# A change to a kernel

A Trainium2 kernel in raw Bass. Each change is traced through the code before it is run; then its result is given, and at the end why.

## The inputs

The reference program's inputs, by name, type and shape:

~~~text
x: float32 [32, 128, 128]
cond_1024: float32 [32, 128]
fside_Bx1x1024x16_0: float32 [32, 1, 128, 16]
itok_B_14_1018: int32 [32]
L0_cond_W_f: float32 [128, 128]
L0_cond_b_f: float32 [128]
L0_cond_W_i: float32 [128, 128]
L0_cond_b_i: float32 [128]
L0_cond_W_h: float32 [128, 128]
L0_cond_b_h: float32 [128]
L1_cond_W_router: float32 [8, 256]
L1_cond_router_bias: float32 [8]
L1_cond_s_w1: float32 [2, 256, 128]
L1_cond_s_w3: float32 [2, 256, 128]
L1_cond_s_w2: float32 [2, 128, 256]
L1_cond_r_w1: float32 [8, 128, 128]
L1_cond_r_w2: float32 [8, 128, 128]
L2_cond_W: float32 [128, 128]
L2_cond_fc_bias: float32 [128]
~~~

## The kernel

This version passes the check below.

~~~python
import concourse.bass as bass
from concourse import mybir
from contextlib import ExitStack
B, S, D = 32, 128, 128
R = 16
E = 8
SHARED = 2
GB = 4
N = GB * S
GROUPS = B // GB
PAD = S + 1
EPS = 1e-8
KEEP = 0.8
BIG = 3.0e38
SU = SHARED * 2
NH = 6
WF, WI, WH = 0, 1, 2
W1, W3, WR = 0, SU, 2 * SU
UPS = 2 * SU + E
X_CHUNKS = ((0, 1), (1, 2), (2, 3), (3, GROUPS))
COND, BIASES, ROUTER, ROUTE_BIAS, INDEX, RANK = 0, B, B + 4, B + 4 + 2 * E, B + 4 + 3 * E, B + 6 + 3 * E
SMALL = RANK + E
GATE_STEPS = 23
SETUP_STEPS = 8
def build(nc, xT, small_in, vT, uD, itok, gatesT, s1T, s3T, s2T, r1T, r2T, wlT, c_eye, outT):
    F32, F32R, I32 = mybir.dt.float32, mybir.dt.float32r, mybir.dt.int32
    ALU, ACT, AX = mybir.AluOpType, mybir.ActivationFunctionType, mybir.AxisListType
    gate_dram = nc.dram_tensor("gate_dram", [GROUPS, E, N], F32, kind="Internal").ap()
    with ExitStack() as ctx:
        def sb(name, shape, dt=F32):
            return ctx.enter_context(nc.sbuf_tensor(name, shape, dt))
        def sem(name):
            return ctx.enter_context(nc.semaphore(name))
        w_gate = sb("w_gate", [128, 3, 128])
        w_raw = sb("w_raw", [128, UPS, 128])
        w_hi = sb("w_hi", [128, UPS, 128], F32R)
        w_lo = sb("w_lo", [128, UPS, 128], F32R)
        w_down = sb("w_down", [128, SU + E, 128])
        w_lin = sb("w_lin", [128, 128])
        small = sb("small", [128, SMALL])
        wr_raw = small[:, ROUTER:ROUTER + 2 * E].rearrange("p (h e) -> p h e", h=2)
        cond = small[:, COND:COND + B]
        biases = small[:, BIASES:BIASES + 4]
        route_bias = small[:, ROUTE_BIAS:ROUTE_BIAS + E]
        rank = small[:, RANK:RANK + E]
        index = small[:, INDEX:INDEX + 2]
        cond_weight = sb("cond_weight", [128, B, E])
        eye = sb("eye", [128, 128])
        eps_col = sb("eps_col", [128, 1])
        ones = sb("ones", [128, 128])
        scan_mask = sb("scan_mask", [128, GB * PAD])
        tok_i = sb("tok_i", [128, B], I32)
        tok_f = sb("tok_f", [128, B])
        keep = sb("keep", [128, B])
        all_zero = sb("all_zero", [128, B])
        hit_a = sb("hit_a", [128, B])
        hit_b = sb("hit_b", [128, B])
        gain = sb("gain", [128, B])
        bias2 = sb("bias2", [128, B])
        route_cond = sb("route_cond", [128, B * E])
        x_all = sb("x_all", [128, B * S])
        forget = sb("forget", [128, N])
        inp = sb("inp", [128, N])
        gate_sum = sb("gate_sum", [128, N])
        log_sum = sb("log_sum", [128, N])
        inv_sum = sb("inv_sum", [128, N])
        forget_norm = sb("forget_norm", [128, N])
        inp_cand = sb("inp_cand", [128, N])
        new_info = sb("new_info", [128, N])
        log_ret = sb("log_ret", [128, GB * PAD])
        log_cum = sb("log_cum", [128, GB * PAD])
        scaling = sb("scaling", [128, N])
        retained = sb("retained", [128, N])
        scaled = sb("scaled", [128, GB * PAD])
        scaled_cum = sb("scaled_cum", [128, GB * PAD])
        hidden = sb("hidden", [128, N])
        x1 = [sb(f"x1_{p}", [128, N]) for p in range(2)]
        x1_hi = [sb(f"x1_hi{p}", [128, N], F32R) for p in range(2)]
        x1_lo = [sb(f"x1_lo{p}", [128, N], F32R) for p in range(2)]
        logits = sb("logits", [128, GB * E])
        score = sb("score", [128, GB * E])
        t8 = {n: sb(n, [128, GB, E]) for n in
              ("biased", "top1", "ranked1", "one1", "rest", "top2", "ranked2", "one2", "chosen", "kept", "even",
               "gate_a")}
        t1 = {n: sb(n, [128, GB]) for n in
              ("max1", "first1", "max2", "first2", "denom", "denom_eps", "inv_denom", "valid", "gain_valid",
               "fallback")}
        gate_pad = sb("gate_pad", [128, 128])
        gate_T = sb("gate_T", [GB * E, 128])
        gates = [sb(f"gates{p}", [128, E * N]) for p in range(2)]
        silu = [sb(f"silu{p}", [128, N]) for p in range(2)]
        h_shared = sb("h_shared", [128, SU, N])
        h_gated = [sb(f"h_gated{p}", [128, N]) for p in range(NH)]
        x2 = sb("x2", [128, N])
        v_in = [sb(f"v_in{p}", [128, 128]) for p in range(2)]
        u_in = [sb(f"u_in{p}", [128, N]) for p in range(2)]
        w_eff = [sb(f"w_eff{p}", [128, N]) for p in range(2)]
        x3 = sb("x3", [128, N])
        out_sb = sb("out_sb", [128, N])
        bank = [ctx.enter_context(nc.psum_tensor(f"bank{i}", [128, N], F32)) for i in range(8)]
        ACC, ROUTE, LINEAR = bank[5], bank[6], bank[7]
        LOWRANK = bank[0]
        PAIRS = ((bank[1], bank[2]), (bank[3], bank[4]), (bank[0], bank[1]), (bank[2], bank[3]))
        GATE_BANKS = (bank[4], bank[0], bank[1])
        UP = (bank[2], bank[3], bank[4], bank[0], bank[1], bank[2], bank[3], bank[4])
        wg_loaded, small_loaded, consts_loaded = sem("wg_loaded"), sem("small_loaded"), sem("consts_loaded")
        s1_loaded, s3_loaded, r1_loaded = sem("s1_loaded"), sem("s3_loaded"), sem("r1_loaded")
        down_loaded = sem("down_loaded")
        x_loaded = [sem(f"x{c}_loaded") for c in range(len(X_CHUNKS))]
        v_loaded = [sem(f"v_loaded{p}") for p in range(2)]
        u_loaded = [sem(f"u_loaded{p}") for p in range(2)]
        gate_stored = sem("gate_stored")
        gates_loaded = [[sem(f"gates_loaded{p}{h}") for h in range(2)] for p in range(2)]
        out_stored = sem("out_stored")
        pool_ready, pads_ready = sem("pool_ready"), sem("pads_ready")
        keep_ready, kept_counted = sem("keep_ready"), sem("kept_counted")
        setup_step, cond_routed, route_cond_ready = sem("setup_step"), sem("cond_routed"), sem("route_cond_ready")
        shared_split, routed_split = sem("shared_split"), sem("routed_split")
        gates_mm = sem("gates_mm")
        forget_ready, inp_ready, inp_cand_ready = sem("forget_ready"), sem("inp_ready"), sem("inp_cand_ready")
        gate_sum_ready, log_sum_ready, inv_sum_ready = sem("gate_sum_ready"), sem("log_sum_ready"), sem("inv_sum_ready")
        forget_norm_ready, new_info_ready = sem("forget_norm_ready"), sem("new_info_ready")
        log_ret_ready, log_cum_ready = sem("log_ret_ready"), sem("log_cum_ready")
        scaling_ready, retained_ready = sem("scaling_ready"), sem("retained_ready")
        scaled_ready, scaled_cum_ready, hidden_ready = sem("scaled_ready"), sem("scaled_cum_ready"), sem("hidden_ready")
        x1_ready, x1_hi_ready, x1_lo_ready = sem("x1_ready"), sem("x1_hi_ready"), sem("x1_lo_ready")
        route_mm, logits_ready, score_ready = sem("route_mm"), sem("logits_ready"), sem("score_ready")
        gate_step, gates_T_mm, gates_T_ready = sem("gate_step"), sem("gates_T_mm"), sem("gates_T_ready")
        shared_mm, silu_ready, h_shared_ready = sem("shared_mm"), sem("silu_ready"), sem("h_shared_ready")
        expert_mm, gelu_ready, h_gated_ready, down_mm = sem("expert_mm"), sem("gelu_ready"), sem("h_gated_ready"), sem("down_mm")
        x2_ready = sem("x2_ready")
        lowrank_mm, w_eff_ready, linear_mm = sem("lowrank_mm"), sem("w_eff_ready"), sem("linear_mm")
        act2_ready, x3_ready, out_ready = sem("act2_ready"), sem("x3_ready"), sem("out_ready")
        block = ctx.enter_context(nc.Block())
        def cols(g):
            return slice(g * N, (g + 1) * N)
        def seq(t):
            return t[:].rearrange("p (b s) -> p b s", b=GB)
        @block.sync
        def _(sp):
            def load_x(c):
                a, b = X_CHUNKS[c]
                sp.dma_start(x_all[:, a * N:b * N], xT[:, a * N:b * N]).then_inc(x_loaded[c], 16)
            def load_lowrank(g):
                if g >= 2:
                    sp.wait_ge(lowrank_mm, g - 1)
                sp.dma_start(v_in[g % 2][0:GB * R], vT[:, g * D:(g + 1) * D]).then_inc(v_loaded[g % 2], 16)
                sp.dma_start(u_in[g % 2][0:GB * R], uD[:, cols(g)]).then_inc(u_loaded[g % 2], 16)
            def spread_gates(g):
                sp.wait_ge(gates_T_ready, g + 1)
                sp.dma_start(gate_dram[g].rearrange("e (b t) -> b e t", b=GB), gate_T[:]).then_inc(gate_stored, 16)
                sp.wait_ge(gate_stored, 16 * (g + 1))
                if g >= 2:
                    sp.wait_ge(h_gated_ready, E * (g - 1))
                for h in range(2):
                    half = gate_dram[g, h * E // 2:(h + 1) * E // 2].rearrange("e t -> (e t)")
                    sp.dma_start(gates[g % 2][:, h * E * N // 2:(h + 1) * E * N // 2],
                                 half.partition_broadcast(128)).then_inc(gates_loaded[g % 2][h], 16)
            def store(g):
                sp.wait_ge(out_ready, g + 1)
                sp.dma_start(outT[:, cols(g)], out_sb[:]).then_inc(out_stored, 16)
            load_x(0)
            load_x(1)
            sp.dma_start(w_raw[:, W1:W3, :], s1T).then_inc(s1_loaded, 16)
            sp.dma_start(w_raw[:, W3:WR, :], s3T).then_inc(s3_loaded, 16)
            sp.wait_ge(pool_ready, 3)
            load_lowrank(0)
            sp.dma_start(w_lin[:], wlT).then_inc(consts_loaded, 16)
            sp.dma_start(w_raw[:, WR:UPS, :], r1T).then_inc(r1_loaded, 16)
            sp.dma_start(eye[:], c_eye).then_inc(consts_loaded, 16)
            sp.dma_start(w_down[:, 0:SU], s2T).then_inc(down_loaded, 16)
            sp.dma_start(w_down[:, SU:], r2T).then_inc(down_loaded, 16)
            load_x(2)
            load_lowrank(1)
            load_x(3)
            spread_gates(0)
            load_lowrank(2)
            spread_gates(1)
            for g in range(2, GROUPS):
                store(g - 2)
                if g + 1 < GROUPS:
                    load_lowrank(g + 1)
                spread_gates(g)
            store(GROUPS - 2)
            store(GROUPS - 1)
            sp.wait_ge(out_stored, 16 * GROUPS)
        @block.scalar
        def _(act):
            def load_table(name):
                nc.scalar.preload_act_table_set(name)
            def sigmoids(g):
                act.wait_ge(gates_mm, 3 * g + 1)
                if g >= 1:
                    act.wait_ge(forget_norm_ready, g)
                nc.scalar.activation(forget[:], GATE_BANKS[0][:], ACT.Sigmoid, bias=biases[:, 0:1])\
                    .then_inc(forget_ready, 1)
                act.wait_ge(gates_mm, 3 * g + 2)
                if g >= 1:
                    act.wait_ge(inp_cand_ready, g)
                nc.scalar.activation(inp[:], GATE_BANKS[1][:], ACT.Sigmoid, bias=biases[:, 1:2]).then_inc(inp_ready, 1)
            def inverses(g):
                act.wait_ge(gate_sum_ready, g + 1)
                nc.scalar.activation(log_sum[:], gate_sum[:], ACT.Ln, bias=eps_col[:, 0:1]).then_inc(log_sum_ready, 1)
                act.wait_ge(log_sum_ready, g + 1)
                if g >= 1:
                    act.wait_ge(new_info_ready, g)
                nc.scalar.activation(inv_sum[:], log_sum[:], ACT.Exp, scale=-1.0).then_inc(inv_sum_ready, 1)
            def retentions(g):
                act.wait_ge(forget_norm_ready, g + 1)
                nc.scalar.activation(seq(log_ret)[:, :, 1:PAD], seq(forget_norm), ACT.Ln, bias=eps_col[:, 0:1])\
                    .then_inc(log_ret_ready, 1)
            def scalings(g):
                act.wait_ge(log_cum_ready, g + 1)
                if g >= 1:
                    act.wait_ge(scaled_ready, g)
                for j in range(GB):
                    last = nc.scalar.activation(scaling[:, j * S:(j + 1) * S], log_cum[:, j * PAD:j * PAD + S], ACT.Exp,
                                                scale=-1.0, bias=log_cum[:, j * PAD + S:(j + 1) * PAD])
                last.then_inc(scaling_ready, 1)
                if g >= 1:
                    act.wait_ge(hidden_ready, g)
                nc.scalar.activation(seq(retained), seq(log_cum)[:, :, 1:PAD], ACT.Exp).then_inc(retained_ready, 1)
            def scores(g):
                act.wait_ge(logits_ready, g + 1)
                nc.scalar.activation(score[:], logits[:], ACT.Sigmoid).then_inc(score_ready, 1)
            def split_x1(g):
                act.wait_ge(x1_ready, g + 1)
                nc.scalar.activation(x1_hi[g % 2][:], x1[g % 2][:], ACT.Copy).then_inc(x1_hi_ready, 1)
            def silus(g):
                for s in range(SU):
                    k = SU * g + s
                    act.wait_ge(shared_mm, k + 1)
                    if k >= 2:
                        act.wait_ge(h_shared_ready, k - 1)
                    nc.scalar.activation(silu[s % 2][:], PAIRS[s][0][:], ACT.Silu).then_inc(silu_ready, 1)
            def gelu(g, e):
                act.wait_ge(expert_mm, E * g + e + 1)
                nc.scalar.activation(UP[e][:], UP[e][:], ACT.Gelu).then_inc(gelu_ready, 1)
            def linear(g):
                act.wait_ge(linear_mm, g + 1)
                if g == 0:
                    act.wait_ge(setup_step, SETUP_STEPS)
                for j in range(GB):
                    last = nc.scalar.activation(LINEAR[:, j * S:(j + 1) * S], LINEAR[:, j * S:(j + 1) * S], ACT.Gelu,
                                                bias=bias2[:, GB * g + j:GB * g + j + 1])
                last.then_inc(act2_ready, 1)
            def output(g):
                act.wait_ge(x3_ready, g + 1)
                if g >= 1:
                    act.wait_ge(out_stored, 16 * g)
                for j in range(GB):
                    last = nc.scalar.activation(out_sb[:, j * S:(j + 1) * S], x3[:, j * S:(j + 1) * S], ACT.Copy,
                                                scale=gain[:, GB * g + j:GB * g + j + 1])
                last.then_inc(out_ready, 1)
            load_table("sigmoid_and_others")
            act.dma_start(w_gate[:], gatesT).then_inc(wg_loaded, 16)
            act.dma_start(small[:], small_in).then_inc(small_loaded, 16)
            act.dma_start(tok_i[:], itok.partition_broadcast(128)).then_inc(small_loaded, 16)
            act.wait_ge(small_loaded, 32)
            act.wait_ge(pads_ready, 4)
            sigmoids(0)
            load_table("natural_log_exp_and_others")
            inverses(0)
            retentions(0)
            scalings(0)
            load_table("sigmoid_and_others")
            sigmoids(1)
            scores(0)
            for g in range(GROUPS):
                nxt = g + 1 < GROUPS
                if g == 1:
                    load_table("sigmoid_and_others")
                    scores(1)
                if g >= 1 and nxt:
                    load_table("natural_log_exp_and_others")
                    inverses(g + 1)
                    if g >= 2:
                        output(g - 2)
                    retentions(g + 1)
                    scalings(g + 1)
                elif g >= 2:
                    output(g - 2)
                load_table("silu_and_others")
                silus(g)
                if g == 0:
                    load_table("natural_log_exp_and_others")
                    inverses(1)
                    retentions(1)
                    scalings(1)
                elif nxt:
                    split_x1(g + 1)
                if nxt:
                    load_table("sigmoid_and_others")
                    if g >= 1:
                        scores(g + 1)
                    if g + 2 < GROUPS:
                        sigmoids(g + 2)
                load_table("gelu_and_others")
                for e in range(E):
                    gelu(g, e)
                    if e == 1 and g >= 1:
                        linear(g - 1)
                    if e == 3 and g == 0:
                        split_x1(1)
            output(GROUPS - 2)
            linear(GROUPS - 1)
            output(GROUPS - 1)
        @block.gpsimd
        def _(pool):
            nc.gpsimd.memset(ones[:], 1.0).then_inc(pool_ready, 1)
            for p in range(2):
                nc.gpsimd.memset(v_in[p][:], 0.0)
                last = nc.gpsimd.memset(u_in[p][:], 0.0)
                last.then_inc(pool_ready, 1)
            nc.gpsimd.memset(gate_pad[:], 0.0).then_inc(pool_ready, 1)
            def new_infos(g):
                pool.wait_ge(inv_sum_ready, g + 1)
                pool.wait_ge(inp_cand_ready, g + 1)
                nc.gpsimd.tensor_tensor(new_info[:], inp_cand[:], inv_sum[:], ALU.mult).then_inc(new_info_ready, 1)
            def scale(g):
                pool.wait_ge(scaling_ready, g + 1)
                pool.wait_ge(new_info_ready, g + 1)
                pool.wait_ge(scaled_cum_ready, g)
                nc.gpsimd.tensor_tensor(seq(scaled)[:, :, 1:PAD], seq(scaling), seq(new_info), ALU.mult)\
                    .then_inc(scaled_ready, 1)
            def split_x1(g):
                pool.wait_ge(x1_hi_ready, g + 1)
                nc.gpsimd.tensor_tensor(x1_lo[g % 2][:], x1[g % 2][:], x1_hi[g % 2][:].bitcast(F32), ALU.subtract)\
                    .then_inc(x1_lo_ready, 1)
            def gate_total(g):
                pool.wait_ge(forget_ready, g + 1)
                pool.wait_ge(inp_ready, g + 1)
                pool.wait_ge(log_sum_ready, g)
                nc.gpsimd.tensor_tensor(gate_sum[:], forget[:], inp[:], ALU.add).then_inc(gate_sum_ready, 1)
            gate_total(1)
            for g in range(GROUPS - 1):
                new_infos(g + 1)
                scale(g + 1)
                split_x1(g + 1)
                if g + 2 < GROUPS:
                    gate_total(g + 2)
        @block.vector
        def _(dve):
            tt = nc.vector.tensor_tensor
            def normalize(g):
                dve.wait_ge(inv_sum_ready, g + 1)
                if g >= 1:
                    dve.wait_ge(log_ret_ready, g)
                tt(forget_norm[:], forget[:], inv_sum[:], ALU.mult).then_inc(forget_norm_ready, 1)
            def retention(g):
                dve.wait_ge(log_ret_ready, g + 1)
                if g >= 1:
                    dve.wait_ge(retained_ready, g)
                nc.vector.tensor_tensor_scan(log_cum[:], scan_mask[:], log_ret[:], 0.0, ALU.mult, ALU.add)\
                    .then_inc(log_cum_ready, 1)
            def scaled_sum(g):
                dve.wait_ge(scaled_ready, g + 1)
                nc.vector.tensor_tensor_scan(scaled_cum[:], scan_mask[:], scaled[:], 0.0, ALU.mult, ALU.add)\
                    .then_inc(scaled_cum_ready, 1)
            def hidden_state(g):
                dve.wait_ge(scaled_cum_ready, g + 1)
                dve.wait_ge(retained_ready, g + 1)
                for j in range(GB):
                    last = nc.vector.scalar_tensor_tensor(
                        hidden[:, j * S:(j + 1) * S], retained[:, j * S:(j + 1) * S], cond[:, GB * g + j:GB * g + j + 1],
                        scaled_cum[:, j * PAD + 1:(j + 1) * PAD], ALU.mult, ALU.add)
                last.then_inc(hidden_ready, 1)
            def residual1(g):
                dve.wait_ge(hidden_ready, g + 1)
                tt(x1[g % 2][:], hidden[:], x_all[:, cols(g)], ALU.add).then_inc(x1_ready, 1)
            def candidates(g):
                dve.wait_ge(gates_mm, 3 * g + 3)
                dve.wait_ge(inp_ready, g + 1)
                if g >= 1:
                    dve.wait_ge(new_info_ready, g)
                nc.vector.scalar_tensor_tensor(inp_cand[:], GATE_BANKS[2][:], biases[:, 2:3], inp[:], ALU.add, ALU.mult)\
                    .then_inc(inp_cand_ready, 1)
            def route_logits(g):
                dve.wait_ge(route_mm, g + 1)
                if g >= 1:
                    dve.wait_ge(score_ready, g)
                tt(logits[:], ROUTE[:, 0:GB * E], route_cond[:, g * GB * E:(g + 1) * GB * E], ALU.add)\
                    .then_inc(logits_ready, 1)
            sc = score[:].rearrange("p (b e) -> p b e", b=GB)
            gate_out = gate_pad[:, 0:GB * E].rearrange("p (b e) -> p b e", b=GB)
            def wide(t):
                return t[:].unsqueeze(2).to_broadcast([128, GB, E])
            def per_expert(t):
                return t.unsqueeze(1).to_broadcast([128, GB, E])
            def gate_link(g, done):
                def link(ins, wait=True):
                    nonlocal done
                    ins.then_inc(gate_step, 1)
                    done += 1
                    if wait:
                        dve.wait_ge(gate_step, GATE_STEPS * g + done)
                return link
            def mark_top(link, a, src):
                link(nc.vector.tensor_reduce(t1["max" + a][:], t8[src][:], AX.X, ALU.max))
                link(tt(t8["top" + a][:], t8[src][:], wide(t1["max" + a]), ALU.is_equal))
            def mark_first(link, a):
                link(tt(t8["ranked" + a][:], t8["top" + a][:], per_expert(rank), ALU.mult))
                link(nc.vector.tensor_reduce(t1["first" + a][:], t8["ranked" + a][:], AX.X, ALU.max))
                link(tt(t8["one" + a][:], t8["ranked" + a][:], wide(t1["first" + a]), ALU.is_equal))
            def top_first(g):
                link = gate_link(g, 0)
                dve.wait_ge(score_ready, g + 1)
                if g >= 1:
                    dve.wait_ge(gates_T_mm, g)
                link(tt(t8["biased"][:], sc, per_expert(route_bias), ALU.add))
                mark_top(link, "1", "biased")
            def one_first(g):
                mark_first(gate_link(g, 3), "1")
            def top_second(g):
                link = gate_link(g, 6)
                link(nc.vector.scalar_tensor_tensor(t8["rest"][:], t8["one1"][:], -BIG, t8["biased"][:],
                                                    ALU.mult, ALU.add))
                mark_top(link, "2", "rest")
            def one_second(g):
                mark_first(gate_link(g, 9), "2")
            def chosen_sum(g):
                link = gate_link(g, 12)
                link(tt(t8["chosen"][:], t8["one1"][:], t8["one2"][:], ALU.add))
                link(tt(t8["kept"][:], t8["chosen"][:], sc, ALU.mult))
                link(nc.vector.tensor_reduce(t1["denom"][:], t8["kept"][:], AX.X, ALU.add))
            def chosen_inverse(g):
                link = gate_link(g, 15)
                link(nc.vector.tensor_scalar(t1["denom_eps"][:], t1["denom"][:], 1e-9, None, ALU.add), wait=False)
                link(nc.vector.tensor_scalar(t1["valid"][:], t1["denom"][:], 1e-9, None, ALU.is_gt))
                link(nc.vector.reciprocal(t1["inv_denom"][:], t1["denom_eps"][:]), wait=False)
                link(nc.vector.tensor_scalar(t1["fallback"][:], t1["valid"][:], -0.5, 0.5, ALU.mult, ALU.add))
            def chosen_gates(g):
                link = gate_link(g, 19)
                link(tt(t1["gain_valid"][:], t1["inv_denom"][:], t1["valid"][:], ALU.mult), wait=False)
                link(tt(t8["even"][:], t8["chosen"][:], wide(t1["fallback"]), ALU.mult))
                link(tt(t8["gate_a"][:], t8["kept"][:], wide(t1["gain_valid"]), ALU.mult))
                link(tt(gate_out, t8["gate_a"][:], t8["even"][:], ALU.add), wait=False)
            def gates_out(g):
                dve.wait_ge(gates_T_mm, g + 1)
                if g >= 1:
                    dve.wait_ge(gate_stored, 16 * g)
                nc.vector.tensor_copy(gate_T[:], ROUTE[0:GB * E, 128:256]).then_inc(gates_T_ready, 1)
            def shared(g, s):
                k = SU * g + s
                dve.wait_ge(silu_ready, k + 1)
                nc.vector.scalar_tensor_tensor(h_shared[:, s, :], silu[s % 2][:], 1.0 / SHARED, PAIRS[s][1][:],
                                               ALU.mult, ALU.mult).then_inc(h_shared_ready, 1)
            def expert(g, e):
                k = E * g + e
                dve.wait_ge(gelu_ready, k + 1)
                if e % (E // 2) == 0:
                    dve.wait_ge(gates_loaded[g % 2][e // (E // 2)], 16 * (g // 2 + 1))
                if k >= NH:
                    dve.wait_ge(down_mm, k - NH + 1)
                tt(h_gated[k % NH][:], UP[e][:], gates[g % 2][:, e * N:(e + 1) * N], ALU.mult).then_inc(h_gated_ready, 1)
            def residual2(g):
                dve.wait_ge(down_mm, E * (g + 1))
                if g >= 1:
                    dve.wait_ge(linear_mm, g)
                nc.vector.scalar_tensor_tensor(x2[:], ACC[:], 1.0 / 4, x1[g % 2][:], ALU.mult, ALU.add)\
                    .then_inc(x2_ready, 1)
            def effective(g):
                dve.wait_ge(lowrank_mm, g + 1)
                if g == 0:
                    dve.wait_ge(consts_loaded, 32)
                if g >= 2:
                    dve.wait_ge(linear_mm, g - 1)
                nc.vector.scalar_tensor_tensor(seq(w_eff[g % 2]), seq(LOWRANK), 1.0 / (D * R),
                                               w_lin[:].unsqueeze(1).to_broadcast([128, GB, 128]), ALU.mult, ALU.add)\
                    .then_inc(w_eff_ready, 1)
            def residual3(g):
                dve.wait_ge(act2_ready, g + 1)
                dve.wait_ge(x2_ready, g + 1)
                if g >= 1:
                    dve.wait_ge(out_ready, g)
                tt(x3[:], LINEAR[:], x2[:], ALU.add).then_inc(x3_ready, 1)
            setup = [0]
            def link(ins):
                setup[0] += 1
                ins.then_inc(setup_step, 1)
                dve.wait_ge(setup_step, setup[0])
            nc.vector.memset(eps_col[:], EPS).then_inc(pads_ready, 1)
            nc.vector.memset(seq(log_ret)[:, :, 0:1], 0.0).then_inc(pads_ready, 1)
            nc.vector.memset(seq(scaled)[:, :, 0:1], 0.0).then_inc(pads_ready, 1)
            link(nc.vector.memset(scan_mask[:], 1.0))
            nc.vector.memset(seq(scan_mask)[:, :, 0:1], 0.0).then_inc(pads_ready, 1)
            dve.wait_ge(pads_ready, 4)
            dve.wait_ge(small_loaded, 32)
            tt(cond_weight[:], cond.unsqueeze(2).to_broadcast([128, B, E]),
               wr_raw[:, 1, :].unsqueeze(1).to_broadcast([128, B, E]), ALU.mult).then_inc(keep_ready, 1)
            nc.vector.tensor_scalar(keep[:], cond, KEEP, None, ALU.is_lt).then_inc(keep_ready, 1)
            link(nc.vector.tensor_copy(tok_f[:], tok_i[:]))
            nc.vector.tensor_scalar(hit_a[:], tok_f[:], index[:, 0:1], None, ALU.is_equal)
            link(nc.vector.tensor_scalar(hit_b[:], tok_f[:], index[:, 1:2], None, ALU.is_equal))
            link(tt(hit_a[:], hit_a[:], hit_b[:], ALU.add))
            link(nc.vector.tensor_scalar(bias2[:], cond, biases[:, 3:4], None, ALU.add))
            dve.wait_ge(forget_ready, 1)
            dve.wait_ge(inp_ready, 1)
            tt(gate_sum[:], forget[:], inp[:], ALU.add).then_inc(gate_sum_ready, 1)
            candidates(0)
            dve.wait_ge(kept_counted, 1)
            link(nc.vector.tensor_scalar(all_zero[:], bank[3][:, 0:B], 0.0, None, ALU.is_equal))
            link(tt(hit_b[:], all_zero[:], hit_a[:], ALU.mult))
            link(tt(gain[:], hit_b[:], keep[:], ALU.max))
            nc.vector.tensor_scalar(gain[:], gain[:], 1.0, None, ALU.add).then_inc(keep_ready, 1)
            dve.wait_ge(keep_ready, 3)
            assert setup[0] == SETUP_STEPS, setup
            dve.wait_ge(cond_routed, 1)
            nc.vector.tensor_copy(route_cond[:], bank[2][:, 0:B * E]).then_inc(route_cond_ready, 1)
            dve.wait_ge(route_cond_ready, 1)
            dve.wait_ge(s1_loaded, 16)
            dve.wait_ge(s3_loaded, 16)
            nc.vector.tensor_copy(w_hi[:, W1:WR, :], w_raw[:, W1:WR, :]).then_inc(shared_split, 1)
            normalize(0)
            dve.wait_ge(inp_cand_ready, 1)
            tt(new_info[:], inp_cand[:], inv_sum[:], ALU.mult).then_inc(new_info_ready, 1)
            retention(0)
            dve.wait_ge(shared_split, 1)
            tt(w_lo[:, W1:WR, :], w_raw[:, W1:WR, :], w_hi[:, W1:WR, :].bitcast(F32), ALU.subtract)\
                .then_inc(shared_split, 1)
            dve.wait_ge(scaling_ready, 1)
            dve.wait_ge(new_info_ready, 1)
            tt(seq(scaled)[:, :, 1:PAD], seq(scaling), seq(new_info), ALU.mult).then_inc(scaled_ready, 1)
            scaled_sum(0)
            hidden_state(0)
            residual1(0)
            dve.wait_ge(x1_ready, 1)
            nc.vector.tensor_copy(x1_hi[0][:], x1[0][:]).then_inc(x1_hi_ready, 1)
            dve.wait_ge(x1_hi_ready, 1)
            tt(x1_lo[0][:], x1[0][:], x1_hi[0][:].bitcast(F32), ALU.subtract).then_inc(x1_lo_ready, 1)
            route_logits(0)
            candidates(1)
            effective(0)
            dve.wait_ge(r1_loaded, 16)
            nc.vector.tensor_copy(w_hi[:, WR:UPS, :], w_raw[:, WR:UPS, :]).then_inc(routed_split, 1)
            dve.wait_ge(routed_split, 1)
            tt(w_lo[:, WR:UPS, :], w_raw[:, WR:UPS, :], w_hi[:, WR:UPS, :].bitcast(F32), ALU.subtract)\
                .then_inc(routed_split, 1)
            def first_step():
                top_first(0)
                one_first(0)
                shared(0, 0)
                top_second(0)
                one_second(0)
                shared(0, 1)
                chosen_sum(0)
                shared(0, 2)
                chosen_inverse(0)
                chosen_gates(0)
                shared(0, 3)
                gates_out(0)
                normalize(1)
                retention(1)
                scaled_sum(1)
                hidden_state(1)
                residual1(1)
                candidates(2)
                for e in range(E):
                    expert(0, e)
                    if e == 5:
                        route_logits(1)
            def second_gates():
                top_first(1)
                normalize(2)
                one_first(1)
                top_second(1)
                retention(2)
                residual2(0)
                effective(1)
                one_second(1)
                chosen_sum(1)
                chosen_inverse(1)
                chosen_gates(1)
                gates_out(1)
            def step(g):
                nxt = g + 1 < GROUPS
                if g == 1:
                    second_gates()
                else:
                    if nxt:
                        normalize(g + 1)
                        retention(g + 1)
                    residual2(g - 1)
                    effective(g)
                shared(g, 0)
                if nxt:
                    scaled_sum(g + 1)
                shared(g, 1)
                if nxt:
                    hidden_state(g + 1)
                    residual1(g + 1)
                shared(g, 2)
                shared(g, 3)
                if nxt:
                    route_logits(g + 1)
                    top_first(g + 1)
                    one_first(g + 1)
                if g + 2 < GROUPS:
                    candidates(g + 2)
                expert(g, 0)
                if nxt:
                    top_second(g + 1)
                expert(g, 1)
                if nxt:
                    one_second(g + 1)
                expert(g, 2)
                if nxt:
                    chosen_sum(g + 1)
                expert(g, 3)
                residual3(g - 1)
                if nxt:
                    chosen_inverse(g + 1)
                expert(g, 4)
                if nxt:
                    chosen_gates(g + 1)
                expert(g, 5)
                if nxt:
                    gates_out(g + 1)
                expert(g, 6)
                expert(g, 7)
            first_step()
            for g in range(1, GROUPS):
                step(g)
            residual2(GROUPS - 1)
            residual3(GROUPS - 1)
        @block.tensor
        def _(pe):
            def split_product(out, w, g):
                hi, lo = x1_hi[g % 2][:], x1_lo[g % 2][:]
                nc.tensor.matmul(out, w_hi[:, w, :], hi, start=True, stop=False)
                nc.tensor.matmul(out, w_lo[:, w, :], hi, start=False, stop=False)
                return nc.tensor.matmul(out, w_hi[:, w, :], lo, start=False, stop=True)
            def keep_clock(n):
                for _ in range(n):
                    nc.tensor.matmul(LINEAR[:, 0:128], ones[:], ones[:], start=True, stop=True)
            def gate_waits(g, n):
                if g == 1:
                    pe.wait_ge((forget_ready, inp_ready, inp_cand_ready)[n], 1)
                elif g >= 2 and n == 0:
                    pe.wait_ge(h_shared_ready, SU * (g - 2) + 2)
                elif g >= 2 and n == 1:
                    pe.wait_ge(silu_ready, SU * (g - 2) + 3)
                elif g >= 2:
                    pe.wait_ge(h_shared_ready, SU * (g - 2) + 3)
            def gates_pre(g):
                starts = [a for a, _ in X_CHUNKS]
                if g in starts:
                    pe.wait_ge(x_loaded[starts.index(g)], 16)
                for n in (WF, WI, WH):
                    gate_waits(g, n)
                    nc.tensor.matmul(GATE_BANKS[n][:], w_gate[:, n, :], x_all[:, cols(g)], start=True, stop=True)\
                        .then_inc(gates_mm, 1)
            def lowrank(g):
                pe.wait_ge(v_loaded[g % 2], 16 * (g // 2 + 1))
                pe.wait_ge(u_loaded[g % 2], 16 * (g // 2 + 1))
                if g == 0:
                    pe.wait_ge(inp_ready, 2)
                else:
                    pe.wait_ge(h_gated_ready, E * (g - 1) + 4)
                nc.tensor.matmul(LOWRANK[:], v_in[g % 2][:], u_in[g % 2][:], start=True, stop=True)\
                    .then_inc(lowrank_mm, 1)
            def shared_up(g, s):
                if g == 0 and s == 0:
                    pe.wait_ge(shared_split, 2)
                    pe.wait_ge(x1_lo_ready, 1)
                elif s == 0:
                    pe.wait_ge(x1_lo_ready, g + 1)
                if s == 0:
                    pe.wait_ge(*((inp_cand_ready, 2) if g == 0 else (h_gated_ready, E * (g - 1) + 5)))
                elif s == 1:
                    pe.wait_ge(*((setup_step, SETUP_STEPS - 2) if g == 0 else (h_gated_ready, E * (g - 1) + 7)))
                elif s == 2:
                    pe.wait_ge(w_eff_ready, g + 1)
                else:
                    pe.wait_ge(h_shared_ready, SU * g + 1)
                split_product(PAIRS[s][0][:], W1 + s, g)
                if s == 0:
                    pe.wait_ge(*((route_cond_ready, 1) if g == 0 else (h_gated_ready, E * (g - 1) + 6)))
                elif s == 1:
                    pe.wait_ge(*((forget_ready, 2) if g == 0 else (h_gated_ready, E * (g - 1) + 8)))
                elif s == 2:
                    pe.wait_ge(silu_ready, SU * g + 1)
                else:
                    pe.wait_ge(silu_ready, SU * g + 2)
                split_product(PAIRS[s][1][:], W3 + s, g).then_inc(shared_mm, 1)
            def shared_down(g, s):
                if g == 0 and s == 0:
                    pe.wait_ge(down_loaded, 32)
                if g >= 1 and s == 0:
                    pe.wait_ge(x2_ready, g)
                pe.wait_ge(h_shared_ready, SU * g + s + 1)
                nc.tensor.matmul(ACC[:], w_down[:, s, :], h_shared[:, s, :], start=(s == 0), stop=False)
            def route(g):
                pe.wait_ge(x1_ready, g + 1)
                if g >= 1:
                    pe.wait_ge(gates_T_ready, g)
                for j in range(GB):
                    last = nc.tensor.matmul(ROUTE[:, j * E:(j + 1) * E], x1[g % 2][:, j * S:(j + 1) * S], wr_raw[:, 0, :],
                                            start=True, stop=True)
                last.then_inc(route_mm, 1)
            def transpose_gates(g):
                pe.wait_ge(gate_step, GATE_STEPS * (g + 1))
                if g == 0:
                    pe.wait_ge(consts_loaded, 32)
                nc.tensor.matmul(ROUTE[:, 128:256], gate_pad[:], eye[:], start=True, stop=True).then_inc(gates_T_mm, 1)
            def up(g, e):
                if g == 0 and e == 0:
                    pe.wait_ge(routed_split, 2)
                last_group = g + 2 >= GROUPS
                if e == 0:
                    pe.wait_ge(silu_ready, SU * g + 4)
                elif e == 1:
                    pe.wait_ge(h_shared_ready, SU * g + 4)
                elif e == 2:
                    pe.wait_ge(*((h_shared_ready, SU * g + 2) if last_group else (forget_ready, g + 3)))
                elif e == 3:
                    pe.wait_ge(*((silu_ready, SU * g + 3) if last_group else (inp_ready, g + 3)))
                elif e == 4:
                    pe.wait_ge(*((h_shared_ready, SU * g + 3) if last_group else (inp_cand_ready, g + 3)))
                else:
                    pe.wait_ge(h_gated_ready, E * g + e - 4)
                split_product(UP[e][:], WR + e, g).then_inc(expert_mm, 1)
            def expert_down(g, e):
                k = E * g + e
                pe.wait_ge(h_gated_ready, k + 1)
                nc.tensor.matmul(ACC[:], w_down[:, SU + e, :], h_gated[k % NH][:], start=False, stop=(e == E - 1))\
                    .then_inc(down_mm, 1)
            def linear(g):
                pe.wait_ge(x2_ready, g + 1)
                pe.wait_ge(w_eff_ready, g + 1)
                if g >= 1:
                    pe.wait_ge(x3_ready, g)
                for j in range(GB):
                    last = nc.tensor.matmul(LINEAR[:, j * S:(j + 1) * S], w_eff[g % 2][:, j * S:(j + 1) * S],
                                            x2[:, j * S:(j + 1) * S], start=True, stop=True)
                last.then_inc(linear_mm, 1)
            def step(g):
                nxt = g + 1 < GROUPS
                if g >= 1:
                    lowrank(g)
                shared_up(g, 0)
                shared_up(g, 1)
                if g >= 1:
                    linear(g - 1)
                if g == 1:
                    transpose_gates(1)
                shared_up(g, 2)
                shared_up(g, 3)
                shared_down(g, 0)
                if g >= 1 and nxt:
                    route(g + 1)
                if g == 0:
                    transpose_gates(0)
                shared_down(g, 1)
                if g + 2 < GROUPS:
                    gates_pre(g + 2)
                shared_down(g, 2)
                shared_down(g, 3)
                for e in range(5):
                    up(g, e)
                for e in range(E):
                    expert_down(g, e)
                    if e + 5 < E:
                        up(g, e + 5)
                    if e == 3 and g == 0:
                        route(1)
                    if e == 5 and g >= 1 and nxt:
                        transpose_gates(g + 1)
            pe.wait_ge(pool_ready, 1)
            keep_clock(11)
            pe.wait_ge(wg_loaded, 16)
            gates_pre(0)
            pe.wait_ge(keep_ready, 2)
            nc.tensor.matmul(bank[3][:, 0:B], ones[:], keep[:], start=True, stop=True).then_inc(kept_counted, 1)
            nc.tensor.matmul(bank[2][:, 0:B * E], ones[:], cond_weight[:].rearrange("p b e -> p (b e)"),
                             start=True, stop=True).then_inc(cond_routed, 1)
            gates_pre(1)
            pe.wait_ge(pool_ready, 4)
            keep_clock(4)
            pe.wait_ge(log_cum_ready, 1)
            keep_clock(10)
            pe.wait_ge(scaled_ready, 1)
            keep_clock(10)
            route(0)
            lowrank(0)
            for g in range(GROUPS):
                step(g)
            keep_clock(4)
            linear(GROUPS - 1)
_OUT = (D, B * S)
def kernel(x, cond_1024, fside_Bx1x1024x16_0, itok_B_14_1018, L0_cond_W_f, L0_cond_b_f, L0_cond_W_i, L0_cond_b_i,
           L0_cond_W_h, L0_cond_b_h, L1_cond_W_router, L1_cond_router_bias, L1_cond_s_w1, L1_cond_s_w3, L1_cond_s_w2,
           L1_cond_r_w1, L1_cond_r_w2, L2_cond_W, L2_cond_fc_bias):
    import numpy as np
    import concourse.bacc as bacc
    from concourse.bass_utils import run_bass_kernel_spmd
    def lay(a, *axes):
        a = np.asarray(a)
        return np.ascontiguousarray(a.transpose(*axes) if axes else a)
    fside = np.asarray(fside_Bx1x1024x16_0)
    s_w1, s_w3, s_w2 = (np.asarray(a) for a in (L1_cond_s_w1, L1_cond_s_w3, L1_cond_s_w2))
    f = np.float32
    k = np.arange(128)
    sides = lay(fside[:, 0].reshape(GROUPS, GB, D, R), 1, 3, 0, 2)
    diagonal = np.zeros((GB, R, GROUPS, GB, D), f)
    for b in range(GB):
        diagonal[b, :, :, b, :] = sides[b]
    arrays = {
        "xT": lay(np.asarray(x).reshape(B * S, D), 1, 0),
        "small": np.concatenate([
            lay(cond_1024, 1, 0),
            np.stack([np.asarray(a) for a in (L0_cond_b_f, L0_cond_b_i, L0_cond_b_h, L2_cond_fc_bias)], 1),
            lay(np.asarray(L1_cond_W_router).reshape(E, 2, D), 2, 1, 0).reshape(D, 2 * E),
            np.broadcast_to(np.asarray(L1_cond_router_bias), (128, E)),
            np.stack([k, k - D], 1).astype(f),
            np.broadcast_to((E - np.arange(E)).astype(f), (128, E))], 1),
        "vT": sides.reshape(GB * R, GROUPS * D),
        "uD": diagonal.reshape(GB * R, GROUPS * N),
        "itok": lay(itok_B_14_1018),
        "gatesT": lay(np.stack([np.asarray(a) for a in (L0_cond_W_f, L0_cond_W_i, L0_cond_W_h)]), 2, 0, 1),
        "s1T": lay(s_w1.reshape(SU, 128, D), 2, 0, 1),
        "s3T": lay(s_w3.reshape(SU, 128, D), 2, 0, 1),
        "s2T": lay(s_w2.reshape(SHARED, D, 2, 128), 3, 0, 2, 1).reshape(128, SU, D),
        "r1T": lay(L1_cond_r_w1, 2, 0, 1),
        "r2T": lay(L1_cond_r_w2, 2, 0, 1),
        "wlT": lay(L2_cond_W, 1, 0),
        "c_eye": np.eye(128, dtype=f),
    }
    nc = bacc.Bacc("TRN2", target_bir_lowering=False, num_devices=1)
    args = [nc.dram_tensor(f"in_{n}", a.shape, mybir.dt.from_np(a.dtype), kind="ExternalInput").ap()
            for n, a in arrays.items()]
    out = nc.dram_tensor("out_T", _OUT, mybir.dt.float32, kind="ExternalOutput").ap()
    build(nc, *args, out)
    r = run_bass_kernel_spmd(nc, [{f"in_{n}": a for n, a in arrays.items()}], core_ids=[0])
    outT = r.results[0]["out_T"]
    return np.ascontiguousarray(np.asarray(outT).reshape(D, B, S).transpose(1, 2, 0))
~~~

## The check

Each version is built for the chip and then run in the instruction-level simulator with its race detector on. The run must end, and the outputs must be finite and agree with the reference within bounds. A version can fail by a data race, a semaphore race, a deadlock, NaN or inf, wrong values, a read of memory that it has not written, or a refusal by the build. The simulator fills memory that was never written with NaN and refuses most reads of bytes that still belong to an earlier tile.

## Change 1, to the kernel above

~~~diff
--- before.py
+++ after.py
@@ -14,6 +14,7 @@
 BIG = 3.0e38
 SU = SHARED * 2
 NH = 6
+HALF = N // 2
 WF, WI, WH = 0, 1, 2
 W1, W3, WR = 0, SU, 2 * SU
 UPS = 2 * SU + E
@@ -96,6 +97,7 @@
         u_in = [sb(f"u_in{p}", [128, N]) for p in range(2)]
         w_eff = [sb(f"w_eff{p}", [128, N]) for p in range(2)]
         x3 = sb("x3", [128, N])
+        x2_gain = sb("x2_gain", [128, N])
         out_sb = sb("out_sb", [128, N])
         bank = [ctx.enter_context(nc.psum_tensor(f"bank{i}", [128, N], F32)) for i in range(8)]
         ACC, ROUTE, LINEAR = bank[5], bank[6], bank[7]
@@ -103,6 +105,7 @@
         PAIRS = ((bank[1], bank[2]), (bank[3], bank[4]), (bank[0], bank[1]), (bank[2], bank[3]))
         GATE_BANKS = (bank[4], bank[0], bank[1])
         UP = (bank[2], bank[3], bank[4], bank[0], bank[1], bank[2], bank[3], bank[4])
+        LAST = (bank[7], bank[6], bank[0], bank[1])
         wg_loaded, small_loaded, consts_loaded = sem("wg_loaded"), sem("small_loaded"), sem("consts_loaded")
         s1_loaded, s3_loaded, r1_loaded = sem("s1_loaded"), sem("s3_loaded"), sem("r1_loaded")
         down_loaded = sem("down_loaded")
@@ -131,6 +134,8 @@
         x2_ready = sem("x2_ready")
         lowrank_mm, w_eff_ready, linear_mm = sem("lowrank_mm"), sem("w_eff_ready"), sem("linear_mm")
         act2_ready, x3_ready, out_ready = sem("act2_ready"), sem("x3_ready"), sem("out_ready")
+        last_x2_ready, last_linear_mm, last_act2_ready = sem("last_x2_ready"), sem("last_linear_mm"), sem("last_act2_ready")
+        x2_gain_ready, last_out_ready = sem("x2_gain_ready"), sem("last_out_ready")
         block = ctx.enter_context(nc.Block())
         def cols(g):
             return slice(g * N, (g + 1) * N)
@@ -182,8 +187,11 @@
                     load_lowrank(g + 1)
                 spread_gates(g)
             store(GROUPS - 2)
-            store(GROUPS - 1)
-            sp.wait_ge(out_stored, 16 * GROUPS)
+            for h in range(2):
+                sp.wait_ge(last_out_ready, h + 1)
+                start = (GROUPS - 1) * N + h * HALF
+                sp.dma_start(outT[:, start:start + HALF], x3[:, h * HALF:(h + 1) * HALF]).then_inc(out_stored, 16)
+            sp.wait_ge(out_stored, 16 * (GROUPS + 1))
         @block.scalar
         def _(act):
             def load_table(name):
@@ -303,8 +311,11 @@
                     if e == 3 and g == 0:
                         split_x1(1)
             output(GROUPS - 2)
-            linear(GROUPS - 1)
-            output(GROUPS - 1)
+            for j in range(GB):
+                act.wait_ge(last_linear_mm, j + 1)
+                column = GB * (GROUPS - 1) + j
+                nc.scalar.activation(LAST[j][:, 0:S], LAST[j][:, 0:S], ACT.Gelu, bias=bias2[:, column:column + 1])\
+                    .then_inc(last_act2_ready, 1)
         @block.gpsimd
         def _(pool):
             nc.gpsimd.memset(ones[:], 1.0).then_inc(pool_ready, 1)
@@ -621,8 +632,26 @@
             first_step()
             for g in range(1, GROUPS):
                 step(g)
-            residual2(GROUPS - 1)
-            residual3(GROUPS - 1)
+            last = GROUPS - 1
+            dve.wait_ge(down_mm, E * GROUPS)
+            dve.wait_ge(linear_mm, last)
+            for h in range(2):
+                half = slice(h * HALF, (h + 1) * HALF)
+                nc.vector.scalar_tensor_tensor(x2[:, half], ACC[:, half], 1.0 / 4, x1[last % 2][:, half], ALU.mult, ALU.add)\
+                    .then_inc(last_x2_ready, 1)
+            for j in range(GB):
+                dve.wait_ge(last_x2_ready, j // 2 + 1)
+                nc.vector.tensor_scalar(x2_gain[:, j * S:(j + 1) * S], x2[:, j * S:(j + 1) * S],
+                                        gain[:, GB * last + j:GB * last + j + 1], None, ALU.mult).then_inc(x2_gain_ready, 1)
+            dve.wait_ge(out_ready, last)
+            for j in range(GB):
+                dve.wait_ge(last_act2_ready, j + 1)
+                dve.wait_ge(x2_gain_ready, j + 1)
+                done = nc.vector.scalar_tensor_tensor(x3[:, j * S:(j + 1) * S], LAST[j][:, 0:S],
+                                                      gain[:, GB * last + j:GB * last + j + 1],
+                                                      x2_gain[:, j * S:(j + 1) * S], ALU.mult, ALU.add)
+                if j % 2:
+                    done.then_inc(last_out_ready, 1)
         @block.tensor
         def _(pe):
             def split_product(out, w, g):
@@ -785,8 +814,13 @@
             lowrank(0)
             for g in range(GROUPS):
                 step(g)
-            keep_clock(4)
-            linear(GROUPS - 1)
+            pe.wait_ge(x3_ready, GROUPS - 1)
+            keep_clock(1)
+            last = GROUPS - 1
+            for j in range(GB):
+                pe.wait_ge(last_x2_ready, j // 2 + 1)
+                nc.tensor.matmul(LAST[j][:, 0:S], w_eff[last % 2][:, j * S:(j + 1) * S], x2[:, j * S:(j + 1) * S],
+                                 start=True, stop=True).then_inc(last_linear_mm, 1)
 _OUT = (D, B * S)
 def kernel(x, cond_1024, fside_Bx1x1024x16_0, itok_B_14_1018, L0_cond_W_f, L0_cond_b_f, L0_cond_W_i, L0_cond_b_i,
            L0_cond_W_h, L0_cond_b_h, L1_cond_W_router, L1_cond_router_bias, L1_cond_s_w1, L1_cond_s_w3, L1_cond_s_w2,
~~~

### Trace

1. Hunks in order, with GROUPS = 8, N = 512, S = 128.
 - `HALF = N // 2` = 256 columns.
 - A new SBUF tensor `x2_gain` [128, 512] fp32.
 - `LAST` aliases banks 7, 6, 0 and 1.
 - Five new semaphores: `last_x2_ready`, `last_linear_mm`, `last_act2_ready`, `x2_gain_ready`, `last_out_ready`.
 - SP: `store(7)` becomes two half stores from `x3`, and the final wait becomes `16 * (GROUPS + 1)`.
 - ACT: `linear(7)` and `output(7)` become four Gelus on `LAST[j]`, without the gain copy.
 - DVE: `residual2(7)` and `residual3(7)` become two x2 halves, four gain products and four final sums into `x3`.
 - PE: `keep_clock(4)` and `linear(7)` become a wait on `x3_ready`, one clock matmul and four matmuls into separate banks.

2. Space and names. `x2_gain` adds 2 KiB per partition. The large tensors (`gates` 32 KiB, the three up-weight arrays 24 KiB, `x_all` 16 KiB and the many 2 KiB tiles) bring the whole to about 172 KiB, well under the usable 208 KiB or so on the Trainium skill's page "SBUF — State Buffer". `LAST` takes no PSUM. The semaphores come to about 75 in total. The local names `last`, `half` and `done` do not disturb nested helpers, which assign their own `last` or take `done` as a parameter.

3. SP counts. `store(0)` to `store(6)` add 7 × 16 = 112 to `out_stored`. The halves add 32, giving 144 = 16 × 9, which the last wait asks for. Could an earlier threshold be met by the wrong DMA? The last ACT threshold is in `output(6)`: `act.wait_ge(out_stored, 16 * g)` = 96. `store(6)` first waits for `out_ready` 7, which `output(6)` raises after that wait. So only stores 0 to 5 can have counted there. The three stores that may be in flight together are met only by their full total. The half stores cover columns 3584:3840 and 3840:4096 of `outT`; no gap or overlap remains.

4. Removed increments. `x2_ready`, `linear_mm`, `act2_ready`, `x3_ready` and `out_ready` now stop at 7 instead of 8. Does any surviving wait need 8? `shared_down(7, 0)` wants `x2_ready` 7; `residual3(6)` wants `act2_ready` 7 and `x2_ready` 7; the new code wants `linear_mm` 7, `x3_ready` 7 and `out_ready` 7. The waits for 8 sat in the removed calls of group 7. No starved wait is left.

5. The x2 halves on DVE. `dve.wait_ge(down_mm, E * GROUPS)` waits for 64, the last accumulation into ACC. `dve.wait_ge(linear_mm, last)` waits for 7, so `linear(6)` has finished reading the old `x2`. The other old reader, `residual3(6)`, stands earlier on DVE itself, before `expert(7, 7)`, whose `h_gated_ready` 64 PE awaits before it raises `down_mm` to 64, so the `down_mm` wait covers that read too. The halves write columns 0:256 and 256:512, and raise `last_x2_ready` to 1 and 2. ACC is bank 5, and PE's remaining matmuls go to banks 7, 6, 0 and 1, so no PE write meets this read.

6. PE's tail. `pe.wait_ge(x3_ready, GROUPS - 1)` is met by `residual3(6)` in DVE's step 7, after it has read LINEAR; `keep_clock(1)` may then overwrite bank 7. Can this wait stall the chain that feeds it? `residual3(6)` needs `act2_ready` 7, from ACT's `linear(6)` after Gelu e = 1, which needs `linear_mm` 7 from PE's step 7, already issued. Its `out_ready` 6 comes from `output(5)` before `silus(7)`. The order has no cycle.

7. Operands of the four matmuls. For j = 0 and 1 the wait is `last_x2_ready` 1; for j = 2 and 3 it is 2, matching the halves read. The old `pe.wait_ge(w_eff_ready, g + 1)` is gone from this place. Is `w_eff[1]` for group 7 still ordered? `shared_up(7, 2)` carries `pe.wait_ge(w_eff_ready, g + 1)` = 8, earlier on PE. That line supplies the missing order.

8. Old readers of the four banks.
 - Bank 7: step 6 covers DVE; ACT's Gelu precedes `act2_ready` 7.
 - Bank 0 is `UP[3]` and bank 1 is `UP[4]`. `expert_down(7, 7)` waits for `h_gated_ready` 64, after `expert(7, 3)` and `expert(7, 4)`, whose `gelu_ready` waits cover ACT.
 - Bank 6: `gates_out(7)` reads ROUTE columns 128:256, and PE never waits for `gates_T_ready` 8. Does another path order it? `spread_gates(7)` waits for `gates_T_ready` 8 before its DMA; `gates_loaded` then gates `expert(7, 0)`, whose `h_gated_ready` PE awaits. `route_logits(7)` read columns 0:32 before `score_ready`, `gate_step` and the last transpose. Both reads lie before `LAST[1]`.

9. ACT's four Gelus. Gelu j waits for `last_linear_mm` j + 1, and uses `bias2` columns 28 to 31. `gelu_and_others` was loaded in iteration 7 and no later load replaces it. `bias2` was covered by the `setup_step` wait in `linear(0)`. While ACT works in `LAST[j]`, PE may be in `LAST[j+1]`, a different bank; each hand-over to DVE is by `last_act2_ready` j + 1. The "PSUM — Partial Sum Buffer" page of the Trainium skill makes bank × quadrant the collision unit, and each bank here has one user at a time.

10. Final DVE work. Product j waits for its x2 half, and sum j for `x2_gain_ready` j + 1, so the same-engine read-after-write hazards have semaphores. `gain` was complete at `keep_ready` 3. Each sum has one PSUM tensor input and one SBUF tensor input, with a per-partition pointer scalar, all fp32 and starting at partition 0. Algebra: gain·gelu + gain·x2, the same as the removed gain·(gelu + x2).

11. Reuse of `x3`. ACT's `output(6)` reads it; `dve.wait_ge(out_ready, last)` = 7 precedes every new write. The increment comes after the last of the four ACT copies, and ACT is strict FIFO. The half stores wait for `last_out_ready` 1 after j = 1 and 2 after j = 3; sums j = 0 and 2 precede those on the FIFO DVE queue. Columns 0:256 and 256:512 are therefore complete when sent.

12. Weighing: the riskiest new access is the matmul into bank 6, as its last DVE reader is ordered only through SP's DMA chain and `expert_down`'s `pe.wait_ge(h_gated_ready, k + 1)`; that chain closes it. The dropped `w_eff_ready` wait is covered by `shared_up(7, 2)`, and `x3` reuse by `out_ready` 7. Counts, operands and arithmetic agree, so a pass is forecast.

Verdict before the run: it passes the check (chance of passing: 93 in 100).

### Result

The version passed the check. It also gave the right result on a Trainium2 chip.

## Why change 1 passed

A near version failed with a data race:

~~~text
PsumBankConflict: PSUM bank conflict (core 0): Activation READ(bank7) and the earlier PE WRITE(bank7) both use PSUM bank 7, partitions 0-31, and nothing orders them: the earlier instruction is PE instruction #622 and engine Activation is only synchronized with PE instructions through #620.
Prior Instruction I-2729 :  PE Matmult wait:S[last_x2_ready]>=2 out=[dt.float32@bank7_set+384:[[512, 128], [1, 128]]] in=[dt.float32@x2_set+384:[[512, 128], [1, 128]], dt.float32@w_eff1_set+384:[[512, 128], [1, 128]]] start_tensor_calc=True stop_tensor_calc=True tile_size=(128, 128) tile_position=(0, 0)  update:S[last_linear_mm]++1
[cut]
~~~

From that version to this one:

~~~diff
--- before.py
+++ after.py
@@ -106,4 +106,5 @@
         GATE_BANKS = (bank[4], bank[0], bank[1])
         UP = (bank[2], bank[3], bank[4], bank[0], bank[1], bank[2], bank[3], bank[4])
+        LAST = (bank[7], bank[6], bank[0], bank[1])
         wg_loaded, small_loaded, consts_loaded = sem("wg_loaded"), sem("small_loaded"), sem("consts_loaded")
         s1_loaded, s3_loaded, r1_loaded = sem("s1_loaded"), sem("s3_loaded"), sem("r1_loaded")
@@ -312,8 +313,8 @@
             output(GROUPS - 2)
             for j in range(GB):
-                act.wait_ge(last_linear_mm, j // 2 + 1)
+                act.wait_ge(last_linear_mm, j + 1)
                 column = GB * (GROUPS - 1) + j
-                nc.scalar.activation(LINEAR[:, j * S:(j + 1) * S], LINEAR[:, j * S:(j + 1) * S], ACT.Gelu,
-                                     bias=bias2[:, column:column + 1]).then_inc(last_act2_ready, 1)
+                nc.scalar.activation(LAST[j][:, 0:S], LAST[j][:, 0:S], ACT.Gelu, bias=bias2[:, column:column + 1])\
+                    .then_inc(last_act2_ready, 1)
         @block.gpsimd
         def _(pool):
@@ -647,5 +648,5 @@
                 dve.wait_ge(last_act2_ready, j + 1)
                 dve.wait_ge(x2_gain_ready, j + 1)
-                done = nc.vector.scalar_tensor_tensor(x3[:, j * S:(j + 1) * S], LINEAR[:, j * S:(j + 1) * S],
+                done = nc.vector.scalar_tensor_tensor(x3[:, j * S:(j + 1) * S], LAST[j][:, 0:S],
                                                       gain[:, GB * last + j:GB * last + j + 1],
                                                       x2_gain[:, j * S:(j + 1) * S], ALU.mult, ALU.add)
@@ -819,8 +820,6 @@
             for j in range(GB):
                 pe.wait_ge(last_x2_ready, j // 2 + 1)
-                done = nc.tensor.matmul(LINEAR[:, j * S:(j + 1) * S], w_eff[last % 2][:, j * S:(j + 1) * S],
-                                        x2[:, j * S:(j + 1) * S], start=True, stop=True)
-                if j % 2:
-                    done.then_inc(last_linear_mm, 1)
+                nc.tensor.matmul(LAST[j][:, 0:S], w_eff[last % 2][:, j * S:(j + 1) * S], x2[:, j * S:(j + 1) * S],
+                                 start=True, stop=True).then_inc(last_linear_mm, 1)
 _OUT = (D, B * S)
 def kernel(x, cond_1024, fside_Bx1x1024x16_0, itok_B_14_1018, L0_cond_W_f, L0_cond_b_f, L0_cond_W_i, L0_cond_b_i,
~~~

The easiest place to break is the handover of the last group's Gelu from PE to ACT. `LAST = (bank[7], bank[6], bank[0], bank[1])` gives each of the four products its own bank. Gelu j waits `last_linear_mm` j + 1 and then touches only `LAST[j]`, so PE's later matmuls are in other banks. DVE reads `LAST[j]` after `last_act2_ready` j + 1, and nothing writes that bank again.

The near version put all four products into LINEAR, bank 7, and raised `last_linear_mm` only after j = 1 and j = 3. Its first Gelus therefore needed only count 1, and nothing ordered them against PE's j = 2 and 3 matmuls. The message shows this: instruction #622 waits `last_x2_ready` 2 and writes at +384, which is the j = 3 product, while Activation is ordered only through #620, likely j = 1. Which Gelu read is meant is likely j = 0 or 1.

Disjoint columns did not help. The skill page on PSUM makes the collision unit bank × quadrant, reads and writes alike, and the message names bank 7, partitions 0-31.

The earlier users of the reused banks are closed by `pe.wait_ge(x3_ready, GROUPS - 1)` for bank 7 and by the `h_gated_ready` wait of 64 for banks 6, 0 and 1. A chip run of the near version: not run.

The trace in hindsight. The forecast was right. Step 9 decided it: a different bank for each j, handed on by `last_linear_mm` and `last_act2_ready`; step 8 cleared the banks' old readers. Step 12 has one false claim, "ordered only through SP's DMA chain". `gates_out(7)` is also issued in DVE's `step(6)`, before `expert(6, 6)`, and the DVE queue is strict FIFO, so `h_gated_ready` 64 already follows that read. The recounts hold: 176,396 bytes (172.3 KiB), 74 semaphores, `out_stored` 144, `bias2` columns 28 to 31, `w_eff_ready` 8. The result settles the bank-reuse doubts. No step rested on left-out lines.

To carry over. When a shared PSUM result is split so that another engine starts on early columns, check whether the producer's later matmuls still write that bank. Disjoint columns are no protection; separate banks are, provided each reused bank's old readers are ordered first.
